# A change to a kernel

A Trainium2 kernel in raw Bass. Each change is traced through the code before it is run; then its result is given, and at the end why.

## The inputs

From the reference program:

~~~python
kernel_name = 'mk_macaron_d1_jaxref_r8_ac6f80'
~~~

The reference program's inputs, by name, type and shape:

~~~text
L0_attn_qkv: float32 [4, 1024, 128]
L0_attn_Wq: float32 [128, 128]
L0_attn_bq: float32 [128]
L0_attn_Wk: float32 [128, 32]
L0_attn_bk: float32 [32]
L0_attn_Wv: float32 [128, 32]
L0_attn_bv: float32 [32]
L0_attn_Wo: float32 [128, 128]
L0_attn_bo: float32 [128]
L0_attn_slopes: float32 [16]
L0_ffn_gate_w: float32 [8, 128]
L0_ffn_lb_bias: float32 [8]
L0_ffn_expert_gate_w: float32 [8, 64, 128]
L0_ffn_expert_up_w: float32 [8, 64, 128]
L0_ffn_expert_down_w: float32 [8, 128, 64]
L0_ffn_shared_gate_w: float32 [128, 128]
L0_ffn_shared_up_w: float32 [128, 128]
L0_ffn_shared_down_w: float32 [128, 128]
~~~

## The kernel

This version passes the check below. Parts that the changes do not touch are left out, as marked.

~~~python
from collections import namedtuple
from contextlib import ExitStack
import concourse.bass as bass
from concourse import mybir
F32 = mybir.dt.float32
BF16 = mybir.dt.bfloat16
ALU = mybir.AluOpType
ACT = mybir.ActivationFunctionType
AX = mybir.AxisListType
P = 128
BATCH, SEQ, DM = 4, 1024, 128
TILES = BATCH * SEQ // P
GT = 4
GN = GT * P
GROUPS = TILES // GT
HEADS, KVH, DH = 16, 4, 8
HPG = HEADS // KVH
UNITS = BATCH * KVH
EXPERTS, INTER = 8, 64
HT = (EXPERTS * INTER + 2 * INTER) // P
MT = EXPERTS * INTER // P
EPS = 1e-5
LOWEST = -3e38
QSCALE = float(DH) ** -0.5
BIAS_ROWS = 9
RUNS = [(0, 3), (1, 2), (2, 1)]
PARTS = sum(n for _, n in RUNS)
PRODS = DH * PARTS
K1 = BIAS_ROWS + PRODS
K2 = K1 + 2
RG = 64
SLOTS = 2
assert K2 <= RG and HPG == 2 * SLOTS
LOADS = 6
STORES = len(RUNS) + PARTS
HEAD_ORDER = (0, 2, 1, 3)
HALF = 512
QT = HALF // P
STEPS = [(j, kt) for j in range(2) for kt in range(QT * (j + 1))]
NSTEP = len(STEPS)
NEXP = NSTEP * SLOTS
def pass1_pieces():
    pairs = range(0, HPG, SLOTS)
    out = [(1, h, 2, 0, 2 * P, True) for h in pairs]
    out += [(t, h, 1, 0, P * (t + 1), True) for t in (2, 3) for h in HEAD_ORDER]
    out += [(0, h, 4, 0, P, True) for h in pairs]
    out += [(QT, h, 1, 0, HALF, False) for h in HEAD_ORDER]
    out += [(QT + 1, h, 2, HALF, 2 * P, True) for h in pairs]
    out += [(QT + 1, h, 1, 0, HALF, False) for h in HEAD_ORDER]
    for t in (2, 3):
        out += [(QT + t, h, 1, HALF, P * (t + 1), True) for h in HEAD_ORDER]
        out += [(QT + t, h, 1, 0, HALF, False) for h in HEAD_ORDER]
    return out
PIECES = pass1_pieces()
NP1 = len(PIECES)
FIRST_HALF = sum(t < QT for t, *_ in PIECES)
SECOND_STACK = PIECES.index((0, 0, 4, 0, P, True))
PER_STEP = [(2, 1, 0, 0), (0, 1, 1, 0), (0, 2, 2, 1), (0, 2, 0, 0), (0, 3, 0, 0), (0, 2, 0, 1),
            (0, 3, 1, 1), (1, 0, 2, 1), (0, 2, 0, 1), (0, 2, 0, 0), (1, 0, 2, 0), (2, 1, 0, 0)]
assert sum(map(sum, PER_STEP)) == NP1 and len(PER_STEP) == NSTEP
def part(s, k):
    start = sum(map(sum, PER_STEP[:s])) + sum(PER_STEP[s][:k])
    return range(start, start + PER_STEP[s][k])
RING, SBANK, OBANK = 3, 3, 7
LAG, PR_BUFS = 2, 5
BO_PARTS = 8
TILE_ORDER = [(c, i) for c in range(GROUPS) for i in (MT, *range(MT))]
FRONT = (0, 1, 2, 2, 2, 2, 2, 2)
FRONT_END = sum(FRONT)
SEL_AT, TOPS_AT = FRONT_END + 7, FRONT_END + 12
SLOPES_AT = FRONT_END + 14
MASK_BUFS, MASK_PARTS = 2, 2
AHEAD = GROUPS // 2
def front_tiles(c):
    return range(sum(FRONT[:c]), sum(FRONT[:c + 1]))
EARLY = [(0, 0), (0, 0), (0, 0), (0, 2), (2, 1), (2, 1), (2, 1), (2, 1)]
assert len(EARLY) == GROUPS
def early(c, k):
    start = sum(map(sum, EARLY[:c])) + sum(EARLY[c][:k])
    return range(start, start + EARLY[c][k])
EARLY_END = sum(map(sum, EARLY))
TAIL = (3, 4)
LAST_SPLIT = EARLY_END + sum(TAIL) + 3
assert FIRST_HALF <= early(GROUPS - 1, 1).start and LAST_SPLIT < NP1
W1_STEP = 0
EV1_STEP = 3
EV0_STEP = QT + LAG
OT1_STEP = 4
OT0_STEP = 6
W0_STEP = 5
FFN_SEMS = ("ve", "rs", "xn", "T", "xA", "gl", "lg", "sig", "sel", "mT", "mk", "md", "hm", "G", "U", "sg", "h", "tot", "tops",
            "wds", "Y", "yT", "T2", "x", "ch_up", "ch_down", "ve2", "rs2", "xn2", "Tb", "xTb", "Q", "K", "V", "qf",
            "kf", "pq", "pk", "v", "dw0", "dw1", "out")
FfnSems = namedtuple("FfnSems", FFN_SEMS)
def after(eng, sem, value):
    if value > 0:
        eng.wait_ge(sem, value)
class Chain:
    def __init__(self, eng, sem):
        self.eng, self.sem = eng, sem
        self.base, self.n = 0, 0
    def at(self, base):
        self.base, self.n = base, 0
    def link(self, ins):
        self.n += 1
        ins.then_inc(self.sem, 1)
        self.eng.wait_ge(self.sem, self.base + self.n)
class Ring:
    def __init__(self):
        self.emptied = []
    def take(self, sem, value):
        n = len(self.emptied)
        self.emptied.append((sem, value))
        return n % RING, n
def over_groups(body):
    for c in range(GROUPS):
        body(c, c % 2, c == 0, c == GROUPS - 1)
def over_units(body):
    for i in range(UNITS):
        body(i, i % 2, i == 0, i == UNITS - 1)
def macaron(nc, dram, out):
    ctx = ExitStack()
    with ctx:
        def sb(name, shape, dt=F32):
            return ctx.enter_context(nc.sbuf_tensor(name, shape, dt))
        def sem(name):
            return ctx.enter_context(nc.semaphore(name))
        ps = ctx.enter_context(nc.psum_tensor("ps", [P, 8, 512], F32))
        q_scr = nc.dram_tensor("q_scr", [BATCH, HEADS * DH, PARTS, SEQ], BF16, kind="Internal").ap()
        k_scr = nc.dram_tensor("k_scr", [BATCH, KVH * DH, PARTS, SEQ], BF16, kind="Internal").ap()
        sel_scr = nc.dram_tensor("sel_scr", [EXPERTS, TILES * P], BF16, kind="Internal").ap()
        bias_scr = nc.dram_tensor("bias_scr", [HEADS, BIAS_ROWS, SEQ], BF16, kind="Internal").ap()
# ... lines 133 to 147 left out
        wds = sb("wds", [P, HT, P])
# ... lines 149 to 151 left out
        wkv = sb("wkv", [P, 2 * KVH * DH])
# ... lines 153 to 155 left out
        bk = sb("bk", [P, 1])
# ... lines 157 to 161 left out
        h_all = sb("h_all", [P, GROUPS, HT, GN])
# ... lines 163 to 168 left out
        xnT = sb("xnT", [P, 2, GN])
# ... lines 170 to 177 left out
        yT = sb("yT", [P, 2, GN])
        qf = sb("qf", [P, GN])
        kf = sb("kf", [P, P])
        qres, kres = sg[:, 0, :], sg[:, 1, 0:P]
        qp = sb("qp", [P, 2, 3, GN], BF16)
        kp = sb("kp", [P, 2, 3, P], BF16)
# ... lines 184 to 203 left out
        SW = TILES * EXPERTS
# ... lines 205 to 230 left out
        def ffn_sems(n):
            return FfnSems(*[sem(f"f{n}_{name}") for name in FFN_SEMS])
        f1, f2 = ffn_sems(1), ffn_sems(2)
        a_ld = [[sem("a_ld_first_even"), sem("a_ld_first_odd")], [sem("a_ld_second_even"), sem("a_ld_second_odd")]]
# ... lines 235 to 238 left out
        a_wc = sem("a_wc")
        a_wd = [sem("a_wd_first"), sem("a_wd_second")]
        a_sc = sem("a_sc")
        a_ex = sem("a_ex")
        a_pv = sem("a_pv")
        a_ov = sem("a_ov")
        a_on = sem("a_on")
        a_ch = sem("a_ch")
        o_an, o_T, o_aT, o_y, o_x, o_bo = (sem(f"o_{n}") for n in ("an", "T", "aT", "y", "x", "bo"))
        block = ctx.enter_context(nc.Block())
        def xt(c):
            return x[:, bass.ds(c * GT, GT), :]
        def bank(b):
            return ps[:, b, :]
        def y_bank(qkv, par):
            return 7 if qkv else par
        def yT_bank(qkv, par):
            return 3 if qkv else 2 + par
        @block.sync
        def _(sp):
            xd = dram["x"].rearrange("(c t p) f -> c p t f", t=GT, p=P)
            def load(names, s):
                for dst, name in names:
                    sp.dma_start(dst[tuple(slice(None) for _ in dst.shape)], dram[name]).then_inc(s, 16)
            sp.dma_start(xt(0), xd[0]).then_inc(s_x[0], 16)
            sp.dma_start(xt(1), xd[1]).then_inc(s_x[1], 16)
            load(ffn_loads, s_w)
            for c in range(2, GROUPS):
                sp.dma_start(xt(c), xd[c]).then_inc(s_x[c], 16)
            load(const_loads, s_const)
            load(late_loads, s_late)
            def store_choice(f):
                sp.wait_ge(f.mk, 1)
                rows = sel_scr.rearrange("e (a t p) -> a t e p", a=2, p=P)
                for a in range(2):
                    sp.dma_start(rows[a], selT[:, a, :]).then_inc(f.md, 16)
                sp.wait_ge(f.md, 16 * 2)
            def load_mask(f, c):
                after(sp, f.hm, MASK_PARTS * (c - MASK_BUFS + 1))
                rows = sel_scr.rearrange("(m k) n -> k m n", k=2)
                for k in range(2):
                    src = rows[k, None, :, c * GN:c * GN + GN].broadcast_to([INTER, MT, GN])
                    sp.dma_start(expert_mask[c % MASK_BUFS][k * INTER:k * INTER + INTER], src)\
                        .then_inc(s_mask[c % MASK_BUFS], 16)
# ... lines 283 to 306 left out
            def load_stack(i, par, g, half):
                s = a_ld[half][par]
                n = slice(half * HALF, half * HALF + HALF)
                for r in range(2):
                    at, h0 = RG * r, SLOTS * r
                    sp.dma_start(qs[at:at + BIAS_ROWS, par, half, :, :],
                                 bias_scr[HPG * g + h0:HPG * g + h0 + SLOTS, :, n].rearrange("h r n -> r h n"))\
                        .then_inc(s, 16)
                    sp.dma_start(ks[at + BIAS_ROWS:at + K1, par, n], k_units[i, :, n]).then_inc(s, 16)
                    sp.dma_start(qs[at + BIAS_ROWS:at + K1, par, half, :, :],
                                 q_units[i, h0:h0 + SLOTS, :, n].rearrange("h m n -> m h n")).then_inc(s, 16)
            def load_maxima(i, par, j):
                sp.wait_ge(a_wc, 2 * i + j + 1)
                for r in range(2):
                    w = HPG * QT
                    sp.dma_start(qs[RG * r + K1:RG * r + K2, par, j, :, :],
                                 wt[w * r:w * r + w, j, :])\
                        .then_inc(a_wd[j], 16)
# ... lines 325 to 344 left out
            def reload(i, g):
                sp.wait_ge(a_ex, NEXP * (i - 2) + SLOTS * 2 * QT)
                load_stack(i, g % 2, g, 0)
                sp.wait_ge(a_ex, NEXP * (i - 1))
                load_stack(i, g % 2, g, 1)
            def unit_loads(i, par, first, last):
                load_maxima(i, par, 1)
                if not last:
                    load_maxima(i + 1, 1 - par, 0)
                if i + 2 < UNITS:
                    reload(i + 2, (i + 2) % KVH)
# ... lines 356 to 367 left out
        def _(pool):
            pool.memset(mhalf[:, :], -0.5)
            pool.memset(ones[:, :], 1.0)
            pool.memset(mask_w[:, 0:HALF - P], 0.0)
            pool.memset(vb[:, :, :, :], 0.0).then_inc(s_init, 1)
            pool.wait_ge(s_init, 1)
            pool.memset(vb[:, :, :, DH:DH + 1], 1.0).then_inc(s_init, 1)
            def clear_keys():
                pool.wait_ge(s_init, 2)
                pool.memset(ks[:, :, :], 1.0).then_inc(s_kz, 1)
                pool.wait_ge(s_kz, 1)
            def rsqrt(c, par, ve_sem, xn_sem, rs_sem):
                pool.wait_ge(ve_sem, c + 1)
                after(pool, xn_sem, c - 1)
                pool.tensor_tensor(rstd[:, par, :], ve[:, par, :], mhalf[:, :], ALU.pow).then_inc(rs_sem, 1)
                pool.wait_ge(rs_sem, c + 1)
            def mask_hidden(f, n, c):
                uses = (n * GROUPS + c) // MASK_BUFS + 1
                w = MT // MASK_PARTS
                for part in range(MASK_PARTS):
                    tiles = slice(w * part, w * part + w)
                    pool.wait_ge(f.h, HT * c + 1 + w * part + w)
                    if part == 0:
                        pool.wait_ge(s_mask[c % MASK_BUFS], 32 * uses)
                    pool.tensor_tensor(h_all[:, c, tiles, :], h_all[:, c, tiles, :], expert_mask[c % MASK_BUFS][:, tiles, :],
                                       ALU.mult).then_inc(f.hm, 1)
            over_groups(lambda c, par, first, last: rsqrt(c, par, f1.ve, f1.xn, f1.rs))
            clear_keys()
            pool.wait_ge(f1.xn, GROUPS)
            for c in range(AHEAD):
                mask_hidden(f1, 0, c)
            for c in range(AHEAD):
                rsqrt(c, c % 2, f1.ve2, f1.xn2, f1.rs2)
                mask_hidden(f1, 0, AHEAD + c)
            for c in range(AHEAD, GROUPS):
                rsqrt(c, c % 2, f1.ve2, f1.xn2, f1.rs2)
            pool.wait_ge(s_late, 16 * len(late_loads))
            pool.wait_ge(f1.rs2, GROUPS)
            pool.wait_ge(f1.xn2, GROUPS)
            def add_bo(n):
                w = TILES // BO_PARTS
                t = slice(n * w, n * w + w)
                pool.tensor_tensor(x[:, t, :], x[:, t, :], bo[:, None, :].broadcast_to([P, w, P]), ALU.add)\
                    .then_inc(o_bo, 1)
            def load_v(i, par):
                after(pool, a_pv, NSTEP * (i - 1))
                pool.tensor_copy(vb[:, par, :, 0:DH], v_all[:, i, :, :]).then_inc(a_vb, 1)
            def values_and_bo(i, par, first, last):
                if not last:
                    load_v(i + 1, 1 - par)
                if i < BO_PARTS:
                    add_bo(i)
            pool.wait_ge(f1.v, GROUPS)
            load_v(0, 0)
            over_units(values_and_bo)
            pool.wait_ge(o_bo, BO_PARTS)
            over_groups(lambda c, par, first, last: rsqrt(c, par, f2.ve, f2.xn, f2.rs))
            for c in range(GROUPS):
                mask_hidden(f2, 1, c)
        @block.scalar
        def _(act):
# ... lines 429 to 431 left out
            def constants():
                act.wait_ge(s_init, 2)
                act.wait_ge(s_const, 16 * len(const_loads))
                act.activation(cb[:, :, :], c128[:, 0:7 * P].rearrange("p (a n) -> p a n", n=P), copy).then_inc(s_cb, 1)
                act.activation(mask_w[:, HALF - P:HALF], c128[:, 7 * P:8 * P], copy).then_inc(s_cb, 1)
            def stack_constants():
                act.wait_ge(s_late, 16 * len(late_loads))
                act.activation(bqs[:, :], bq[:, :], copy, scale=QSCALE).then_inc(s_cb, 1)
                act.wait_ge(s_kz, 1)
                for r in range(2):
                    rows = slice(RG * r, RG * r + BIAS_ROWS)
                    for par in range(2):
                        act.activation(ks[rows, par, :], krows[rows, :], copy).then_inc(s_ks0, 1)
                act.wait_ge(s_cb, 3)
            def ffn_up(f, load_constants):
                def silu(k, b):
                    act.wait_ge(f.G, k + 1)
                    after(act, f.h, k - 1)
                    act.activation(sg[:, b, :], bank(3 + b), ACT.Silu).then_inc(f.sg, 1)
                def front(c, par, first, last):
                    act.wait_ge(f.T, c + 1)
                    act.activation(xnT_all[:, c, :], bank(7 * par), copy).then_inc(f.xA, 1)
                    for k in front_tiles(c):
                        silu(k, k % 2)
                    if load_constants and c == GROUPS - 2:
                        constants()
                over_groups(front)
                act.wait_ge(f.lg, GROUPS)
                act.activation(sc, lg, ACT.Sigmoid).then_inc(f.sig, 1)
                for k in range(FRONT_END, len(TILE_ORDER)):
                    if k == SEL_AT:
                        act.wait_ge(f.mT, 1)
                        act.activation(selT.rearrange("p a n -> p (a n)"), ps[:, 2, 0:P].bitcast(BF16), copy)\
                           .then_inc(f.mk, 1)
                    silu(k, k % 2)
            def ffn_down(f, qkv):
                def y_T(c, par):
                    act.wait_ge(f.Y, c + 1)
                    after(act, f.T2, c - 1)
                    act.activation(yT[:, par, :], bank(y_bank(qkv, par)), copy).then_inc(f.yT, 1)
                def xn_T(c, par):
                    act.wait_ge(f.Tb, c + 1)
                    after(act, f.K, c - 1)
                    act.activation(xnT[:, par, :], bank(3), copy).then_inc(f.xTb, 1)
                def qk(c, par):
                    act.wait_ge(f.Q, c + 1)
                    after(act, f.pq, c)
                    after(act, f.dw1 if par else f.dw0, 8 * STORES * (c - par))
                    act.activation(qp[:, par, 0, :], bank(5), ACT.Identity, bias=bqs[:, 0:1], scale=QSCALE)
                    act.activation(qf[:, :], bank(5), ACT.Identity, bias=bqs[:, 0:1], scale=QSCALE)\
                       .then_inc(f.qf, 1)
                    act.wait_ge(f.K, c + 1)
                    after(act, f.pk, c)
                    act.activation(kp[:, par, 0, :], ps[:, 6, 0:P], ACT.Identity, bias=bk[:, 0:1])
                    act.activation(kf[:, :], ps[:, 6, 0:P], ACT.Identity, bias=bk[:, 0:1]).then_inc(f.kf, 1)
                def body(c, par, first, last):
                    if qkv and not first:
                        xn_T(c - 1, 1 - par)
                    if not last:
                        y_T(c + 1, 1 - par)
                    if qkv and not first:
                        qk(c - 1, 1 - par)
                y_T(0, 0)
                over_groups(body)
                if qkv:
                    xn_T(GROUPS - 1, 1)
                    qk(GROUPS - 1, 1)
            def out_evac(i, j):
                act.wait_ge(a_pv, NSTEP * i + (QT if j == 0 else NSTEP))
                after(act, a_on, 2 * i + j - 1)
                act.activation(osb[:, j, :], bank(OBANK), copy).then_inc(a_ov, 1)
            def attention():
                def body(i, par, first, last):
                    for s, (j, kt) in enumerate(STEPS):
                        lo = max(0, kt - QT * j) * P
                        after(act, a_pv, NSTEP * i + s - PR_BUFS + 1)
                        for p in range(SLOTS):
                            m = SLOTS * s + p
                            act.wait_ge(a_sc, NEXP * i + m + 1)
                            b = SBANK + 2 * p
                            act.activation(pr[:, (NSTEP * i + s) % PR_BUFS, p:HPG:SLOTS, lo:HALF], ps[:, b:b + 2, lo:HALF], ACT.Exp)\
                               .then_inc(a_ex, 1)
                            if p == 0 and s == EV1_STEP and not first:
                                out_evac(i - 1, 1)
                            if p == 0 and s == EV0_STEP:
                                out_evac(i, 0)
                over_units(body)
                out_evac(UNITS - 1, 1)
            def out_proj():
                def body(c, par, first, last):
                    act.wait_ge(o_T, c + 1)
                    after(act, o_y, c - 1)
                    act.activation(yT[:, par, :], bank(par), copy).then_inc(o_aT, 1)
                over_groups(body)
            ffn_up(f1, True)
            stack_constants()
# ... lines 528 to 533 left out
        def _(dve):
            V = ALU
            def slope_parts():
                ch = Chain(dve, s_dve)
                dve.wait_ge(s_const, 16 * len(const_loads))
                for part in range(3):
                    ch.link(dve.tensor_copy(sparts[:, part:part + 1], slope[:, part:part + 1]))
                    ch.link(dve.tensor_copy(slope[:, 4 + part:5 + part], sparts[:, part:part + 1]))
                    if part < 2:
                        ch.link(dve.tensor_tensor(slope[:, part + 1:part + 2], slope[:, part:part + 1],
                                                  sparts[:, part:part + 1], V.subtract))
                ch.link(dve.tensor_scalar(slope[:, 3:4], slope[:, 0:1], -1.0, None, V.mult))
                return ch
# ... lines 547 to 566 left out
            def ln_stats(c, par, ch, s_ve):
                dve.memset(idle[:, 0:1], 0.0)
                for t in range(GT):
                    ins = dve.bn_stats(stats[:, par, t, :], x[:, c * GT + t, :])
                ch.link(ins)
                dve.memset(idle[:, 1:2], 0.0)
                for t in range(GT):
                    ins = dve.bn_aggr(mv[:, par, t, :], stats[:, par, t, :])
                ch.link(ins)
                dve.tensor_scalar(ve[:, par, :], mv[:, par, :, 1], EPS, None, V.add).then_inc(s_ve, 1)
            def ln_apply(c, par, s_rs, s_T, s_xn):
                after(dve, s_T, c)
                dve.wait_ge(s_rs, c + 1)
                for t in range(GT):
                    ins = dve.tensor_scalar(xn[:, t, :], x[:, c * GT + t, :], mv[:, par, t, 0:1],
                                            rstd[:, par, t:t + 1], V.subtract, V.mult)
                ins.then_inc(s_xn, 1)
            def ffn_up(f, first_ffn):
                ch = Chain(dve, f.ch_up)
                LN_LINKS, TOP_LINKS = 2, 17
                def hidden(k):
                    b = k % 2
                    dve.wait_ge(f.U, k + 1)
                    dve.wait_ge(f.sg, k + 1)
                    dve.tensor_tensor(h_all[:, TILE_ORDER[k][0], TILE_ORDER[k][1], :], bank(5 + b), sg[:, b, :], V.mult)\
                       .then_inc(f.h, 1)
                def statistics(c, par):
                    ch.at(LN_LINKS * c)
                    if first_ffn:
                        dve.wait_ge(s_x[c], 16)
                    ln_stats(c, par, ch, f.ve)
                def finish(c, par):
                    dve.wait_ge(f.gl, c + 1)
                    if first_ffn and c == 0:
                        dve.wait_ge(s_small, 16 * len(small_loads))
                    dve.tensor_tensor(lg[:, bass.ds(c * GT, GT), :],
                                      ps[:, 1 + par, 0:GT * EXPERTS].rearrange("p (t e) -> p t e", t=GT),
                                      lb[:, None, :].broadcast_to([P, GT, EXPERTS]), V.add).then_inc(f.lg, 1)
                def front(c, par, first, last):
                    if not last:
                        statistics(c + 1, 1 - par)
                    ln_apply(c, par, f.rs, f.T, f.xn)
                    if c >= 2:
                        finish(c - 2, par)
                    if not first:
                        for k in front_tiles(c - 1):
                            hidden(k)
# ... lines 614 to 616 left out
                def wide(a):
                    return a[:, :, None].broadcast_to([P, TILES, EXPERTS])
                def choose():
                    later = iter(range(FRONT_END, len(TILE_ORDER)))
                    def tile_between():
                        hidden(next(later))
# ... lines 623 to 657 left out
                def scale_down():
                    dve.wait_ge(f.tops, 1)
                    dve.wait_ge(s_late, 16 * len(late_loads))
                    t2 = ps[:, 1, 0:2 * EXPERTS].rearrange("p (w e) -> p w e", w=2)
                    ch.link(dve.tensor_scalar(wmean[:, 1, :], t2[:, 1, :], 1.0, None, V.max))
# ... lines 663 to 669 left out
                    for i in range(MT):
                        dve.tensor_scalar(wds[:, i, :], wd[:, i, :], wrow[:, i:i + 1], None, V.mult)
                    dve.tensor_scalar(wds[:, MT, :], wd[:, MT, :], 0.5, None, V.mult).then_inc(f.wds, 1)
                statistics(0, 0)
                over_groups(front)
# ... lines 675 to 680 left out
                assert SEL_AT < start < TOPS_AT
                for k in range(start, len(TILE_ORDER)):
                    hidden(k)
                    if k == TOPS_AT:
                        scale_down()
                    if first_ffn and k == SLOPES_AT:
                        slopes = slope_parts()
                    if first_ffn and SLOPES_AT < k <= SLOPES_AT + 8:
                        bias_rows(slopes, k - SLOPES_AT - 1)
            def ffn_down(f, qkv):
                ch = Chain(dve, f.ch_down)
                LN_LINKS, SPLIT_LINKS = 2, 2
                LINKS = LN_LINKS + SPLIT_LINKS
                def split(c, par):
                    dve.wait_ge(f.qf, c + 1)
                    dve.tensor_tensor(qres, qf[:, :], qp[:, par, 0, :], V.subtract)
                    dve.wait_ge(f.kf, c + 1)
                    ch.link(dve.tensor_tensor(kres, kf[:, :], kp[:, par, 0, :], V.subtract))
                    dve.tensor_copy(qp[:, par, 1, :], qres)
                    ch.link(dve.tensor_copy(kp[:, par, 1, :], kres))
                    dve.tensor_tensor(qp[:, par, 2, :], qres, qp[:, par, 1, :], V.subtract).then_inc(f.pq, 1)
                    dve.tensor_tensor(kp[:, par, 2, :], kres, kp[:, par, 1, :], V.subtract).then_inc(f.pk, 1)
                def values(c, b, half):
                    dve.wait_ge(f.V, c + 1)
                    vin = ps[:, 4, 0:GT * KVH * DH].rearrange("p (t g d) -> p g t d", t=GT, g=KVH)
                    bias = bv.rearrange("p (g d) -> p g d", g=KVH)[:, :, None, :].broadcast_to([P, KVH, GT, DH])
                    dve.tensor_tensor(v_all[:, KVH * b:KVH * b + KVH, GT * half:GT * half + GT, :], vin, bias, V.add)\
                       .then_inc(f.v, 1)
                def body(c, par, first, last):
                    dve.wait_ge(f.T2, c + 1)
                    y = bank(yT_bank(qkv, par)).rearrange("p (t f) -> p t f", t=GT)
                    dve.tensor_tensor(xt(c), xt(c), y, V.add).then_inc(f.x, 1)
                    if qkv:
                        ch.at(0 if first else LINKS * c - SPLIT_LINKS)
                        dve.wait_ge(f.x, c + 1)
                        ln_stats(c, par, ch, f.ve2)
                        early_maxima(early(c, 0))
                        ln_apply(c, par, f.rs2, f.Tb, f.xn2)
                        if not first:
                            split(c - 1, 1 - par)
                            values(c - 1, (c - 1) // 2, 1 - par)
                        early_maxima(early(c, 1))
                def last_split():
                    ch.at(LINKS * GROUPS - SPLIT_LINKS)
                    split(GROUPS - 1, 1)
                over_groups(body)
                if qkv:
                    rows_out(0, 0, 0)
                    early_maxima(range(EARLY_END, EARLY_END + sum(TAIL)))
                    values(GROUPS - 1, BATCH - 1, 1)
                return last_split
            ring = Ring()
            def reduce(i, n):
# ... lines 734 to 737 left out
                if w == P:
                    m = mx[:, :, 0, 0, h:h + SLOTS]
                else:
                    m = mx[:, t // QT, 0 if diag else 1, t % QT, h:h + per]
                if diag and per == 1:
# ... lines 743 to 754 left out
            def rows_out(i, par, j):
                b, at = ring.take(a_wc, 2 * i + j + 1)
                dve.wait_ge(a_in, at + 1)
                after(dve, a_wd[j], 32 * i)
                dve.tensor_copy(wt[:, j, :], ps[0:2 * HPG * QT, b, 0:P // 2].bitcast(BF16)).then_inc(a_wc, 1)
            def maxima(i, j):
                dve.wait_ge(a_out, NP1 * i + (NP1 if j else FIRST_HALF))
                m = mx[:, 0, 0]
                if j:
                    m = mm_[:, :, :]
                    links.link(dve.tensor_tensor(m, mx[:, 1, 0], mx[:, 1, 1], V.max))
                after(dve, a_wc, 2 * i + j)
                m = m.rearrange("p t (r s) -> p r s t", r=2)
                links.link(dve.tensor_scalar(wb[:, :, 0, :, :], m, -1.0, None, V.mult))
                dve.scalar_tensor_tensor(out=wb[:, :, 1, :, :], in0=m, scalar=-1.0, in1=wb[:, :, 0, :, :],
                                         op0=V.mult, op1=V.subtract).then_inc(a_w, 1)
            def early_maxima(some):
                for n in some:
                    reduce(0, n)
                    if n == FIRST_HALF - 1:
                        maxima(0, 0)
            def attention(last_split):
                def normalise(i, j):
                    b, at = ring.take(a_on, 2 * i + j + 1)
                    after(dve, a_on, 2 * i + j)
                    dve.wait_ge(a_in, at + 1)
                    o = bank(b).rearrange("p (m e) -> p m e", m=QT * HPG)
                    links.link(dve.reciprocal(rden[:, :], o[:, :, DH]))
                    dve.tensor_tensor(
                        attn[:, i, QT * j:QT * j + QT, :].rearrange("p t (h d) -> p (t h) d", h=HPG),
                        o[:, :, 0:DH], rden[:, :, None].broadcast_to([P, QT * HPG, DH]), V.mult)\
                       .then_inc(a_on, 1)
# ... lines 787 to 791 left out
                START_LINKS = 3
                UNIT_LINKS = 2 + 3
                def body(i, par, first, last):
                    links.at(START_LINKS + UNIT_LINKS * i - (0 if first else 1))
                    for s in range(NSTEP):
                        if not last:
                            for n in range(part(s, 0).start, part(s, 3).stop):
                                reduce(i + 1, n)
                                if n == FIRST_HALF - 1:
                                    maxima(i + 1, 0)
                        if s == W1_STEP:
                            rows_out(i, par, 1)
                        if s == OT1_STEP and not first:
                            normalise(i - 1, 1)
                        if s == OT0_STEP:
                            normalise(i, 0)
                        if s == W0_STEP and not last:
                            rows_out(i + 1, 1 - par, 0)
                    if not last:
                        maxima(i + 1, 1)
# ... lines 812 to 814 left out
                def gather(c, b, half, par):
                    after(dve, o_T, c - 1)
                    src = attn[:, bass.ds(KVH * b, KVH), GT * half:GT * half + GT, :]
                    dve.tensor_copy(sg[:, par, :].rearrange("p (t g e) -> p g t e", t=GT, g=KVH), src)\
                       .then_inc(o_an, 1)
                def residual(c, par):
                    dve.wait_ge(o_y, c + 1)
                    dve.tensor_tensor(xt(c), xt(c), bank(2 + par).rearrange("p (t f) -> p t f", t=GT), V.add)\
                       .then_inc(o_x, 1)
# ... lines 824 to 846 left out
        def _(pe):
            def mm(o, l, r, start=True, stop=True):
                return pe.matmul(o, l, r, start=start, stop=stop, skip_group_check=True)
            def turn(src, b):
                for t in range(GT):
                    ins = pe.transpose(ps[:, b, t * P:(t + 1) * P], src(t), ident)
                return ins
            def ffn_up(f):
                def up(k):
                    b = k % 2
                    c, tile = TILE_ORDER[k]
                    xT = xnT_all[:, c, :]
                    after(pe, f.sg, k - 1)
                    mm(bank(3 + b), wg[:, tile, :], xT).then_inc(f.G, 1)
                    after(pe, f.h, k - 1)
                    mm(bank(5 + b), wu[:, tile, :], xT).then_inc(f.U, 1)
                def logits(c, par):
                    pe.wait_ge(f.xA, c + 1)
                    after(pe, f.lg, c - 1)
                    for t in range(GT):
                        ins = mm(ps[:, 1 + par, EXPERTS * t:EXPERTS * t + EXPERTS], xnT_all[:, c, t * P:(t + 1) * P],
                                 gate_w[:, :])
                    ins.then_inc(f.gl, 1)
                def front(c, par, first, last):
                    pe.wait_ge(f.xn, c + 1)
                    after(pe, f.xA, c - 1)
                    turn(lambda t: xn[:, t, :], 7 * par).then_inc(f.T, 1)
                    if not first:
                        logits(c - 1, 1 - par)
                    if c == 1:
                        pe.wait_ge(s_w, 16 * len(ffn_loads))
                    for k in front_tiles(c):
                        up(k)
                def choice_T():
                    pe.wait_ge(s_cb, 2)
                    pe.wait_ge(f.sel, 1)
                    o = ps[:, 2, 0:P].bitcast(BF16)
                    for a in range(2):
                        half = sel[:, TILES // 2 * a:TILES // 2 * a + TILES // 2, :].rearrange("p t e -> p (t e)")
                        ins = pe.transpose(o[:, a * P:(a + 1) * P], half, ident_b)
                    ins.then_inc(f.mT, 1)
                def totals():
                    pe.wait_ge(f.tot, 1)
                    mm(ps[:, 1, 0:2 * EXPERTS], ones[:, :], tot[:, :, :].rearrange("p w e -> p (w e)"))\
                        .then_inc(f.tops, 1)
                over_groups(front)
                logits(GROUPS - 1, 1)
                for k in range(FRONT_END, len(TILE_ORDER)):
                    if k == SEL_AT:
                        choice_T()
                    if k == TOPS_AT:
                        totals()
                    up(k)
            def ffn_down(f, qkv):
                def early_pieces(some):
                    for n in some:
                        if n == 0:
                            pe.wait_ge(a_ld[0][0], 16 * LOADS)
                            pe.wait_ge(s_ks0, 4)
                        if n == SECOND_STACK:
                            pe.wait_ge(a_ld[1][0], 16 * LOADS)
                        piece(0, n)
                def down(c, par, transpose=False):
                    pe.wait_ge(f.hm, MASK_PARTS * (c + 1))
                    after(pe, f.yT, c if qkv else c - 1)
                    for i in range(HT):
                        if transpose and i == HT // 2 + 1:
                            xn_T(c - 2)
                        if transpose and i == HT - 1:
                            early_pieces(early(c - 1, 0))
                        ins = mm(bank(y_bank(qkv, par)), wds[:, i, :], h_all[:, c, i, :], start=(i == 0), stop=(i == HT - 1))
                    ins.then_inc(f.Y, 1)
                def project(c, par):
                    pe.wait_ge(f.xTb, c + 1)
                    after(pe, f.qf, c)
                    mm(bank(5), wq[:, :], xnT[:, par, :]).then_inc(f.Q, 1)
                    w = KVH * DH
                    after(pe, f.v, c)
                    for t in range(GT):
                        ins = mm(ps[:, 4, w * t:w * t + w], xnT[:, par, t * P:(t + 1) * P], wkv[:, w:2 * w])
                    ins.then_inc(f.V, 1)
                    after(pe, f.kf, c)
                    for t in range(GT):
                        ins = mm(ps[w * t:w * t + w, 6, 0:P], wkv[:, 0:w], xnT[:, par, t * P:(t + 1) * P])
                    ins.then_inc(f.K, 1)
                def xn_T(c):
                    pe.wait_ge(f.xn2, c + 1)
                    pe.wait_ge(f.x, c + 1)
                    turn(lambda t: xn[:, t, :], 3).then_inc(f.Tb, 1)
                def body(c, par, first, last):
                    if not last:
                        down(c + 1, 1 - par, qkv and not first)
                    pe.wait_ge(f.yT, c + 1)
                    after(pe, f.x, c if qkv else c - 1)
                    if qkv and last:
                        xn_T(c - 1)
                        early_pieces(early(c, 0))
                    if qkv:
                        after(pe, f.xTb, c)
                    turn(lambda t: yT[:, par, t * P:(t + 1) * P], yT_bank(qkv, par)).then_inc(f.T2, 1)
                    if qkv and not first:
                        project(c - 1, 1 - par)
                        early_pieces(early(c, 1))
                pe.wait_ge(f.wds, 1)
                down(0, 0)
                over_groups(body)
                if qkv:
                    maxima_T(0, 0)
                    early_pieces(range(EARLY_END, EARLY_END + TAIL[0]))
                    xn_T(GROUPS - 1)
                    early_pieces(range(EARLY_END + TAIL[0], EARLY_END + sum(TAIL)))
                    project(GROUPS - 1, 1)
            ring = Ring()
            def slot(emptied_by, value):
                b, n = ring.take(emptied_by, value)
                if n >= RING:
                    pe.wait_ge(*ring.emptied[n - RING])
                return b
            def piece(i, n):
                t, h0, per, k0, w, diag = PIECES[n]
                par = i % 2
                at = RG * (h0 // SLOTS)
                b = slot(a_out, NP1 * i + n + 1)
                for k in range(per):
                    half, h = k // SLOTS, h0 % SLOTS + k % SLOTS
                    q0, key0 = (t + QT * half) * P, k0 + HALF * half
                    ins = mm(ps[:, b, k * w:k * w + w], qs[at:at + K1, par, q0 // HALF, h, q0 % HALF:q0 % HALF + P],
                             ks[at:at + K1, par, key0:key0 + w], start=k == 0, stop=per == 1)
                if per > 1:
                    o = ps[:, b, 0:per * w].rearrange("p (s n) -> p s n", s=per)
                    mask = mask_qk[at:at + RG, :, None, :].broadcast_to([RG, 2, per, P])
                    mm(o[:, :, w - P:w], spread[at:at + RG, 0, :], mask[:, 0], start=False)
                    ins = mm(o[:, :, w - RG:w], spread[at:at + RG, 1, :], mask[:, 1, :, RG:P], start=False)
                ins.then_inc(a_in, 1)
            def maxima_T(i, j):
                b = slot(a_wc, 2 * i + j + 1)
                pe.wait_ge(a_w, 2 * i + j + 1)
                pe.transpose(ps[0:2 * HPG * QT, b, 0:P // 2].bitcast(BF16), wb.rearrange("p r m s t -> p (r m s t)"),
                             ident_b).then_inc(a_in, 1)
            def out_T(i, j):
                b = slot(a_on, 2 * i + j + 1)
                pe.wait_ge(a_ov, 2 * i + j + 1)
                turn(lambda t: osb[:, j, t * P:(t + 1) * P], b).then_inc(a_in, 1)
            def score(i, s, p, par):
                j, kt = STEPS[s]
# ... lines 992 to 1019 left out
            def attention():
                def next_stack(i, par, half):
                    pe.wait_ge(a_ld[half][1 - par], 8 * LOADS * (i + 3 if par else i + 2))
                pe.wait_ge(a_ld[1][0], 16 * LOADS)
                for n in range(EARLY_END + sum(TAIL), NP1):
                    piece(0, n)
                pe.wait_ge(a_wd[0], 32)
                for p in range(SLOTS):
                    score(0, 0, p, 0)
                def body(i, par, first, last):
                    def pieces(s, k):
                        for n in () if last else part(s, k):
                            if n == 0:
                                next_stack(i, par, 0)
                            if n == SECOND_STACK:
                                next_stack(i, par, 1)
                            piece(i + 1, n)
                    for s in range(NSTEP):
                        pieces(s, 0)
                        if s + 1 == QT:
                            pe.wait_ge(a_wd[1], 32 * (i + 1))
                        if s + 1 == NSTEP and not last:
                            pe.wait_ge(a_wd[0], 32 * (i + 2))
                        for p in range(SLOTS):
                            if s + 1 < NSTEP:
                                score(i, s + 1, p, par)
                            elif not last:
                                score(i + 1, 0, p, 1 - par)
                            pieces(s, 1 + p)
                        if s >= LAG:
                            times_v(i, s - LAG, par)
                        elif not first:
                            times_v(i - 1, NSTEP + s - LAG, 1 - par)
                        pieces(s, 3)
                        if s == W1_STEP:
                            maxima_T(i, 1)
                        if s == OT1_STEP and not first:
                            out_T(i - 1, 1)
                        if s == OT0_STEP:
                            out_T(i, 0)
                        if s == W0_STEP and not last:
                            maxima_T(i + 1, 0)
# ... lines 1062 to 1065 left out
            def out_proj():
                def attention_T(c, par):
                    pe.wait_ge(o_an, c + 1)
                    after(pe, o_aT, c - 1)
                    turn(lambda t: sg[:, par, t * P:(t + 1) * P], par).then_inc(o_T, 1)
                def body(c, par, first, last):
                    if not last:
                        attention_T(c + 1, 1 - par)
                    pe.wait_ge(o_aT, c + 1)
                    after(pe, o_x, c - 1)
                    for t in range(GT):
                        ins = mm(ps[:, 2 + par, t * P:(t + 1) * P], yT[:, par, t * P:(t + 1) * P], wo[:, :])
                    ins.then_inc(o_y, 1)
                attention_T(0, 0)
                over_groups(body)
            pe.wait_ge(s_small, 16 * len(small_loads))
            pe.wait_ge(s_init, 2)
            ffn_up(f1)
            pe.wait_ge(s_late, 16 * len(late_loads))
            ffn_down(f1, True)
            attention()
# ... lines 1087 to 1089 left out
def kernel(L0_attn_qkv, L0_attn_Wq, L0_attn_bq, L0_attn_Wk, L0_attn_bk, L0_attn_Wv, L0_attn_bv, L0_attn_Wo,
# ... lines 1091 to 1095 left out
    def arr(a):
        return np.ascontiguousarray(np.asarray(a))
# ... lines 1098 to 1102 left out
        rows = block[RG * half:RG * half + RG]
# ... lines 1104 to 1109 left out
    def up(experts, shared):
        w = np.concatenate([arr(experts).reshape(EXPERTS * INTER, DM), arr(shared)], 0)
        return arr(w.T.reshape(DM, HT, P))
    down = np.concatenate([arr(L0_ffn_expert_down_w).transpose(0, 2, 1).reshape(EXPERTS * INTER, DM),
                           arr(L0_ffn_shared_down_w).T], 0)
    data = {
# ... lines 1116 to 1122 left out
        "bk": arr(np.tile(arr(L0_attn_bk), GT)).reshape(P, 1),
# ... lines 1124 to 1132 left out
    dram = {n: nc.dram_tensor(f"in_{n}", a.shape, F32, kind="ExternalInput").ap() for n, a in data.items()}
    out = nc.dram_tensor("out", (BATCH * SEQ, DM), F32, kind="ExternalOutput").ap()
# ... lines 1135 to 1138 left out
~~~

## The check

Each version is built for the chip and then run in the instruction-level simulator with its race detector on. The run must end, and the outputs must be finite and agree with the reference within bounds. A version can fail by a data race, a semaphore race, a deadlock, NaN or inf, wrong values, a read of memory that it has not written, or a refusal by the build. The simulator fills memory that was never written with NaN and refuses most reads of bytes that still belong to an earlier tile.

## Change 1, to the kernel above

~~~diff
--- before.py
+++ after.py
@@ -89,7 +89,7 @@
 OT0_STEP = 6
 W0_STEP = 5
 FFN_SEMS = ("ve", "rs", "xn", "T", "xA", "gl", "lg", "sig", "sel", "mT", "mk", "md", "hm", "G", "U", "sg", "h", "tot", "tops",
-            "wds", "Y", "yT", "T2", "x", "ch_up", "ch_down", "ve2", "rs2", "xn2", "Tb", "xTb", "Q", "K", "V", "qf",
+            "wds", "Y", "x", "ch_up", "ch_down", "ve2", "rs2", "xn2", "Tb", "xTb", "Q", "K", "V", "qf",
             "kf", "pq", "pk", "v", "dw0", "dw1", "out")
 FfnSems = namedtuple("FfnSems", FFN_SEMS)
 def after(eng, sem, value):
@@ -251,9 +251,7 @@
         def bank(b):
             return ps[:, b, :]
         def y_bank(qkv, par):
-            return 7 if qkv else par
-        def yT_bank(qkv, par):
-            return 3 if qkv else 2 + par
+            return 6 + par if qkv else par
         @block.sync
         def _(sp):
             xd = dram["x"].rearrange("(c t p) f -> c p t f", t=GT, p=P)
@@ -465,10 +463,6 @@
                            .then_inc(f.mk, 1)
                     silu(k, k % 2)
             def ffn_down(f, qkv):
-                def y_T(c, par):
-                    act.wait_ge(f.Y, c + 1)
-                    after(act, f.T2, c - 1)
-                    act.activation(yT[:, par, :], bank(y_bank(qkv, par)), copy).then_inc(f.yT, 1)
                 def xn_T(c, par):
                     act.wait_ge(f.Tb, c + 1)
                     after(act, f.K, c - 1)
@@ -482,20 +476,13 @@
                        .then_inc(f.qf, 1)
                     act.wait_ge(f.K, c + 1)
                     after(act, f.pk, c)
-                    act.activation(kp[:, par, 0, :], ps[:, 6, 0:P], ACT.Identity, bias=bk[:, 0:1])
-                    act.activation(kf[:, :], ps[:, 6, 0:P], ACT.Identity, bias=bk[:, 0:1]).then_inc(f.kf, 1)
+                    act.activation(kp[:, par, 0, :], ps[:, 4, P:2 * P], ACT.Identity, bias=bk[:, 0:1])
+                    act.activation(kf[:, :], ps[:, 4, P:2 * P], ACT.Identity, bias=bk[:, 0:1]).then_inc(f.kf, 1)
                 def body(c, par, first, last):
-                    if qkv and not first:
-                        xn_T(c - 1, 1 - par)
-                    if not last:
-                        y_T(c + 1, 1 - par)
-                    if qkv and not first:
-                        qk(c - 1, 1 - par)
-                y_T(0, 0)
-                over_groups(body)
+                    xn_T(c, par)
+                    qk(c, par)
                 if qkv:
-                    xn_T(GROUPS - 1, 1)
-                    qk(GROUPS - 1, 1)
+                    over_groups(body)
             def out_evac(i, j):
                 act.wait_ge(a_pv, NSTEP * i + (QT if j == 0 else NSTEP))
                 after(act, a_on, 2 * i + j - 1)
@@ -702,13 +689,14 @@
                     dve.tensor_tensor(kp[:, par, 2, :], kres, kp[:, par, 1, :], V.subtract).then_inc(f.pk, 1)
                 def values(c, b, half):
                     dve.wait_ge(f.V, c + 1)
+                    dve.wait_ge(f.kf, c + 1)
                     vin = ps[:, 4, 0:GT * KVH * DH].rearrange("p (t g d) -> p g t d", t=GT, g=KVH)
                     bias = bv.rearrange("p (g d) -> p g d", g=KVH)[:, :, None, :].broadcast_to([P, KVH, GT, DH])
                     dve.tensor_tensor(v_all[:, KVH * b:KVH * b + KVH, GT * half:GT * half + GT, :], vin, bias, V.add)\
                        .then_inc(f.v, 1)
                 def body(c, par, first, last):
-                    dve.wait_ge(f.T2, c + 1)
-                    y = bank(yT_bank(qkv, par)).rearrange("p (t f) -> p t f", t=GT)
+                    dve.wait_ge(f.Y, c + 1)
+                    y = bank(y_bank(qkv, par)).rearrange("p (t f) -> p t f", t=GT)
                     dve.tensor_tensor(xt(c), xt(c), y, V.add).then_inc(f.x, 1)
                     if qkv:
                         ch.at(0 if first else LINKS * c - SPLIT_LINKS)
@@ -908,13 +896,16 @@
                         piece(0, n)
                 def down(c, par, transpose=False):
                     pe.wait_ge(f.hm, MASK_PARTS * (c + 1))
-                    after(pe, f.yT, c if qkv else c - 1)
-                    for i in range(HT):
-                        if transpose and i == HT // 2 + 1:
+                    after(pe, f.x, c - 1)
+                    for t in range(GT):
+                        if transpose and t == GT // 2:
                             xn_T(c - 2)
-                        if transpose and i == HT - 1:
+                        if transpose and t == GT - 1:
                             early_pieces(early(c - 1, 0))
-                        ins = mm(bank(y_bank(qkv, par)), wds[:, i, :], h_all[:, c, i, :], start=(i == 0), stop=(i == HT - 1))
+                        rows = slice(t * P, (t + 1) * P)
+                        for i in range(HT):
+                            ins = mm(ps[:, y_bank(qkv, par), rows], h_all[:, c, i, rows], wds[:, i, :],
+                                     start=(i == 0), stop=(i == HT - 1))
                     ins.then_inc(f.Y, 1)
                 def project(c, par):
                     pe.wait_ge(f.xTb, c + 1)
@@ -927,23 +918,18 @@
                     ins.then_inc(f.V, 1)
                     after(pe, f.kf, c)
                     for t in range(GT):
-                        ins = mm(ps[w * t:w * t + w, 6, 0:P], wkv[:, 0:w], xnT[:, par, t * P:(t + 1) * P])
+                        ins = mm(ps[w * t:w * t + w, 4, P:2 * P], wkv[:, 0:w], xnT[:, par, t * P:(t + 1) * P])
                     ins.then_inc(f.K, 1)
                 def xn_T(c):
                     pe.wait_ge(f.xn2, c + 1)
-                    pe.wait_ge(f.x, c + 1)
+                    after(pe, f.xTb, c)
                     turn(lambda t: xn[:, t, :], 3).then_inc(f.Tb, 1)
                 def body(c, par, first, last):
                     if not last:
                         down(c + 1, 1 - par, qkv and not first)
-                    pe.wait_ge(f.yT, c + 1)
-                    after(pe, f.x, c if qkv else c - 1)
                     if qkv and last:
                         xn_T(c - 1)
                         early_pieces(early(c, 0))
-                    if qkv:
-                        after(pe, f.xTb, c)
-                    turn(lambda t: yT[:, par, t * P:(t + 1) * P], yT_bank(qkv, par)).then_inc(f.T2, 1)
                     if qkv and not first:
                         project(c - 1, 1 - par)
                         early_pieces(early(c, 1))
~~~

### Trace

1. The diff by hunk.
- FFN_SEMS loses `yT` and `T2`.
- `y_bank` becomes `6 + par` for qkv, still `par` otherwise; `yT_bank` goes.
- ScalarE `ffn_down`: `y_T` goes, K is read from bank 4 columns 128..255, and the body is xn_T, qk for c = 0..7, only for qkv.
- VectorE: `values` also waits on `f.kf`; the body waits on `f.Y` and adds bank 6/7 (or 0/1) into x.
- TensorE `down`: operands swapped, four token blocks in one bank, wait `after(pe, f.x, c - 1)`; K goes to bank 4; `xn_T` waits on `f.xTb` in place of `f.x`; the yT transpose and its waits go.

2. Is the swapped product the same value? `mm(ps[:, bank, rows], h_all[:, c, i, rows], wds[:, i, :])` has contraction over 128 hidden rows, M = 128 tokens, N = 128 features, so the output is [token, feature] for block t. `y.rearrange("p (t f) -> p t f", t=GT)` reads it that way and x has tokens on partitions. `wds` is scaled per hidden row, which is still the contraction axis. The shapes and the layout agree.

3. Do four groups in one 2 KiB bank spoil each other? Each start flag clears the written bits of the whole bank, per the Trainium skill's PSUM page, but the data stay. Block t finishes its five matmuls before block t+1 starts, and the inserted `xn_T` (bank 3) and early pieces (banks 0..2) use other banks. Closed.

4. Bank 4 is now shared by V (columns 0..127) and K (128..255). Does any pair of engines overlap there? TensorE for c writes V after `f.v >= c`, then K after `f.kf >= c`. ScalarE reads K after `f.K >= c+1`. VectorE reads V after `f.V >= c+1` and the added `dve.wait_ge(f.kf, c + 1)`, hence after the K writes and both ScalarE reads. The next V write waits for `f.v >= c+1`. One engine at a time for c = 0, 3 and 7. Closed by the added wait.

5. Could that wait hang at the last group? `values(7)` needs kf = 8, from qk(7): Q = 8, pq >= 7 and pk >= 7 from split(6) in VectorE's body(7), and dw1 >= 8*6*6 = 288, the stores of c = 1, 3, 5. `project(7)` needs qf 7, v 7, kf 7, all from c = 6. The tail pieces ahead of it are emptied by `early_maxima` ahead of `values(7)`. No printed cycle; the store lines are left out.

6. `xn_T(c)` lost `wait_ge(f.x, c + 1)`. It waits on `f.xn2 >= c+1`, and xn2 follows x(c) on VectorE, which waits on `f.x`. The bank 3 overwrite is guarded by `f.xTb >= c`. For c = 0, bank 3 was last read by silu(38); xn2 = 1 comes after hidden(39), which waited sg = 40. Closed.

7. Reuse of the y banks inside `ffn_down`: down(2) writes bank 6 after `f.x >= 1`, so the add of group 0 has read it; down(3) writes bank 7 after x >= 2; down(7) after x >= 6. Steady state closed. In f2, banks 0 and 1 are the same as before the change; totals in bank 1 are read before `f.wds`, and bank 0 is read by ScalarE before xA. Closed.

8. Who last used bank 6 before down(0,0) of f1? Before the change, the first `ffn_down` write there was project(0). Now `y_bank(True, 0)` = 6, so down(0,0) writes it. In `ffn_up`, `up(k)` writes `bank(5 + b)`, b = k % 2. TILE_ORDER has 8*5 = 40 entries, so k = 39 gives b = 1, bank 6: 512 columns. `hidden(39)` on VectorE reads all of bank 6 after `f.U >= 40`. Bank 6 is busy at the boundary.

9. Does a wait between up(39) and down(0,0) cover hidden(39)? TensorE issues in turn:
- up(39): `after(pe, f.h, k - 1)` = 38, covering hidden(37) only.
- `s_late`: loads only.
- `pe.wait_ge(f.wds, 1)`. FRONT_END = 0+1+12 = 13, so TOPS_AT = 25; the `f.wds` increment is in scale_down(), called after hidden(25), fourteen tiles ahead of hidden(39).
- `f.hm >= MASK_PARTS * 1` = 2. GpSimd's mask_hidden(0) waits h >= 3 and h >= 5, plus xn = 8 and the mask load. No h = 40.
- `after(pe, f.x, c - 1)` with c = 0 is -1: no wait.
Nothing requires h = 40.

10. Could another chain imply h = 40? `f.x` and `f.xn2` would, since VectorE runs them after the loop, but neither is waited on before the first matmul of down(0,0). The left-out VectorE lines cannot add a TensorE wait, and the printed TensorE section from up(39) to down(0,0) is complete. GpSimd's masking of later groups needs larger h, yet down(0,0) asks for hm = 2 only.

11. Timing at that point: U reaches 40 when up(39) ends, VectorE then starts hidden(39) on bank 6, and TensorE goes straight into block 0 of down(0,0) at bank 6 columns 0..127. All quadrants coincide. The PSUM page says TensorE writing and VectorE reading one bank × quadrant at once is a collision, and here the same bytes are also overwritten. By contrast, bank 7 for down(1,1) is clear: its last front transpose was read before xA = 8, awaited in logits(7).

12. Weighing: the layout, bank 4 sharing, bank 3 reuse and steady-state y banks close. The first use of bank 6 by down(0,0) is unordered with the VectorE read in hidden(39), on every schedule, and it comes early in the run. A hang or a build refusal has no support in the printed lines. The forecast is a data race in PSUM bank 6.

Verdict before the run: it fails with a data race (chance of passing: 4 in 100).

### Result

The version failed with a data race.

~~~text
PsumBankConflict: PSUM bank conflict (core 0): DVE READ(ps) and the earlier PE WRITE(ps) both use PSUM bank 6, partitions 0-31, and nothing orders them: the earlier instruction is PE instruction #157 and engine DVE is only synchronized with PE instructions through #147.
Prior Instruction I-5740 :  PE Matmult out=[dt.float32@ps_set+3200:[[4096, 128], [1, 128]]] in=[dt.float32@wds_set+512:[[640, 128], [1, 128]], dt.float32@h_all_set+2176:[[20480, 128], [1, 128]]] start_tensor_calc=False stop_tensor_calc=True tile_size=(128, 128) tile_position=(0, 0) 
Current Instruction I-2627 : DVE TensorTensor wait:S[f1_sg]>=40 out=[dt.float32@h_all_set+19456:[[20480, 128], [1, 512]]] in=[dt.float32@ps_set+3072:[[4096, 128], [1, 512]], dt.float32@sg_set+512:[[1024, 128], [1, 512]]] op=AluOpType.mult  update:S[f1_h]++1
~~~

## Trying a fix

Step 9 found this. `ps+3072` is bank 6, and `h_all+19456` is group 7, tile 3: `hidden(39)`. PE #157 at `ps+3200`, with `wds+512`, is block 1's last matmul in `down(0, 0)`, ten past #147, `up(39)`. TensorE needs `f.h` at 40 first.

~~~diff
--- before.py
+++ after.py
@@ -935,4 +935,6 @@
                         early_pieces(early(c, 1))
                 pe.wait_ge(f.wds, 1)
+                if qkv:
+                    pe.wait_ge(f.h, len(TILE_ORDER))
                 down(0, 0)
                 over_groups(body)
~~~

`f.h` reaches 40 only when `hidden(39)` has read bank 6, so `down(0, 0)` then follows that read. VectorE needs nothing from TensorE after `up(39)` to get there, so no cycle arises. The second FFN starts in bank 0 and needs no such wait. Banks 3, 4 and 7 and the handover to attention recount clean. The remaining risk is a hidden second fault, perhaps in store lines left out. Chance of passing: 88 in 100.

The patched version passed the check.

The pass confirms the cause; the patched version was not run on a chip. The patch cures the fault with an order that a chip also needs, and nothing of the change is undone. It gives up the overlap of `down(0, 0)` with the last `hidden` tiles. The same wait could stand inside `down` under `c == 0`, before its first matmul.

## Why change 1 failed

The rule comes from the Trainium skill's PSUM page: two engines that use one bank and quadrant need an order between them, whichever columns they touch. Before the change, the first write to bank 6 in `ffn_down` was K in `project(0)`. It waited for `f.xTb`, hence Tb and xn2, which VectorE increments after `hidden(39)`.

By that page, where the two accesses overlap in time, a chip raises a collision and can return wrong reads; columns may also be overwritten before VectorE reads them.

The trace in hindsight. The forecast was right, by the real cause. Steps 8 and 9 decided it, and their counts hold.

Step 5 is false in "dw1 >= 8*6*6 = 288": `STORES = len(RUNS) + PARTS` = 3 + 6 = 9, so the count is 8*9*6 = 432. Its finding on a hang partly rested on left-out store lines. The patched version, which retains the shared bank 4, the `f.kf` wait and the swapped product, settles those doubts for the simulator only. The try's recount of the handover to attention also rested on left-out lines, among them the body of `score`, and the pass settles it in the same way.

To carry over. When a change gives a phase's output a different PSUM bank, find the last use of that bank by each other engine before the phase, read or write, and check that the first new write is ordered after it, directly or through other waits, since the steady-state wait may ask for nothing on the first trips.
